# Attention with bucketed relative bias, then mixing and expert layers

A Trainium2 kernel in raw Bass, and a series of changes to it. Each change is traced through the code, then its result is given.

The attention block handles sixteen pairs of heads, and each engine runs its own program through `steady`: pair 0, a loop of four trips over three pairs, then pairs 13, 14 and 15. The operands `QO`, `KO`, `TT` and `VB` and the context buffer `CT` each hold three sets, and pair p uses set p % 3. Sync loads operands and stores context rows, Pool writes the step rows of `QO` (`steps`) and the value columns of `VB` (`values`), PE forms `scores`, `scores_T`, `band_T` and `values`, ACT takes exponentials and empties PSUM, and the Vector engine finds row maxima. Only semaphores order the engines: `b_ready` rises by 16 per pair, `pv_done` by 8, `a_used` by 32, and `steps_ready` and `vb_ready` by 2. A second block then runs mixing, norms and experts over four chunks.

## The inputs

The reference program's inputs, by name, type and shape:

~~~text
L0_attn_hidden_states: float32 [2, 1024, 128]
L0_attn_Wq: float32 [128, 128]
L0_attn_bq: float32 [128]
L0_attn_Wk: float32 [128, 128]
L0_attn_bk: float32 [128]
L0_attn_Wv: float32 [128, 128]
L0_attn_bv: float32 [128]
L0_attn_rel_bias: float32 [32, 16]
L0_ffn_W_r: float32 [128, 128]
L0_ffn_W_k: float32 [128, 128]
L0_ffn_W_v: float32 [128, 128]
L0_ffn_mu_r: float32 [128]
L0_ffn_mu_k: float32 [128]
L1_attn_lmlg: float32 [128]
L1_attn_theta: float32 [128]
L1_attn_last_conv_init: float32 [128]
L1_attn_ln_w: float32 [128]
L1_attn_ln_b: float32 [128]
L1_attn_w1: float32 [128, 512]
L1_attn_b1: float32 [512]
L1_attn_w2: float32 [512, 128]
L1_attn_b2: float32 [128]
L1_ffn_gate_w: float32 [8, 128]
L1_ffn_w1: float32 [8, 352, 128]
L1_ffn_w3: float32 [8, 352, 128]
L1_ffn_w2: float32 [8, 128, 352]
~~~

## The kernel

This version passes the check below. Parts that the changes do not touch are left out, as marked.

~~~python
import concourse.bass as bass
from concourse import mybir
from concourse.alu_op_type import AluOpType as ALU
from contextlib import ExitStack
import numpy as np
F32 = mybir.dt.float32
F32R = mybir.dt.float32r
U32 = mybir.dt.uint32
ACT = mybir.ActivationFunctionType
AX = mybir.AxisListType
B, S, D = 2, 1024, 128
H = 16
DH = D // H
NB = 32
NBLK = S // 128
PAIRS = B * H // 2
BAND = 32
EPS = 1e-5
DIAG, EDGE, STEP = 0, 256, 416
WCOLS = 544
ROW_STEP = 32
ROW_MAX = 46
ROWS = 48
VW = DH + 1
def buckets(n):
    n = np.maximum(n, 0)
    large = 16 + (np.log(np.maximum(n, 1).astype(np.float32) / np.float32(16)) / np.float32(np.log(2.0))
                  * np.float32(16)).astype(np.int32)
    return np.where(n < 16, n, np.minimum(large, NB - 1))
def bias_selectors():
    sel = np.zeros((NB, WCOLS), np.float32)
    for at, distances, base in ((DIAG, range(-127, 128), 0), (EDGE, range(1, 160), NB - 1), (STEP, [BAND] * 128, 0)):
        for c, n in enumerate(distances):
            sel[buckets(np.array(n)), at + c] += 1
            sel[base, at + c] -= 1
    return sel
def step_rows():
    rows = np.zeros((16, 2 * S + 2), np.float32)
    keys, queries, part = rows[:, :S], rows[:, S:2 * S], rows[:, 2 * S:]
    for r in range(1, NBLK):
        keys[2 * (r - 1):2 * r, :128 * r] = 1
        queries[2 * (r - 1):2 * r, 128 * r:128 * r + 128] = 1
    keys[14:16] = 1
    part[0:14:2, 0] = 1
    part[1:14:2, 1] = 1
    return rows
class Pair:
    def __init__(self, turn, r):
        self.turn, self.r = turn, r
        self.set = r % 3
        self.use = r // 3 + turn
    def __add__(self, n):
        return Pair(self.turn, self.r + n)
    @property
    def n(self):
        return self.turn * 3 + self.r
class Chain:
    def __init__(self, eng, sem, base=0):
        self.eng, self.sem, self.base, self.k = eng, sem, base, 0
    def mark(self, ins):
        self.k += 1
        return ins.then_inc(self.sem, 1)
    def settle(self):
        self.eng.wait_ge(self.sem, self.base + self.k)
AHEAD = 6
MAX_AT = 12
RING = 2 * 16 + 1
KB_BUFS = 4
def ring_slot(j, half):
    return 2 * j + half + (1 if j >= MAX_AT else 0)
def ring_use(slot):
    if slot == 2 * MAX_AT:
        return None
    return divmod(slot - (1 if slot > 2 * MAX_AT else 0), 2)
def attention_block(nc, ctx, io, X, CTXN, ID, later_loads, loaded):
    (x, Wq, bq, Wk, bk, Wv, bv, rel, ident_d, flip_d, sel_d, rows_d) = io
    def dram(name, shape):
        return nc.dram_tensor(name, shape, F32, kind="Internal").ap()
    QD, KD = dram("q_parts", (2, B * D, S)), dram("k_parts", (2, B * D, S))
    WD = dram("bias_vectors", (2 * H, 3, WCOLS))
    MD = dram("row_maxima", (PAIRS, 2, 2, S))
    CD = dram("context_rows", (PAIRS, 2, VW, S))
    def sb(name, shape, dt=F32):
        return ctx.enter_context(nc.sbuf_tensor("sb_" + name, shape, dt))
    def pb(name, shape):
        return ctx.enter_context(nc.psum_tensor(name, shape, F32))
    def sem(name):
        return ctx.enter_context(nc.semaphore(name))
    XT, XN = sb("xn_T", [128, B * S]), sb("xn", [128, 16, D])
    WQ, WK, WV = sb("wq", [D, D]), sb("wk", [D, D]), sb("wv", [D, D])
    BQ, BQS, BK, BV = sb("bq_col", [D, 1]), sb("bq_scaled", [D, 1]), sb("bk_col", [D, 1]), sb("bv_rows", [128, D])
    REL, SEL = sb("rel", [NB, 2 * H]), sb("sel", [NB, WCOLS])
    FLIP, FLIPR = sb("flip", [128, 128]), sb("flip_r", [128, 128], F32R)
    RW = sb("rows", [112, 2 * S + 2])
    SH, SL, STEPV = sb("step_high", [128, PAIRS]), sb("step_low", [128, PAIRS]), sb("step_values", [128, PAIRS])
    W3 = sb("bias_w", [2 * H, 3, WCOLS])
    VH = sb("v_by_pair", [128, PAIRS, NBLK, 16])
    ST, MV = sb("ln_stats", [128, 16, 6]), sb("ln_mv", [128, 16, 2])
    VE, RSTD, MHALF = sb("ln_ve", [128, 16]), sb("ln_rstd", [128, 16]), sb("minus_half", [128, 16])
    QO, KO = sb("q_operand", [128, 3, S], F32R), sb("k_operand", [128, 3, 2 * S], F32R)
    TT = sb("bias_tables", [128, 3, 2, 3, 160], F32R)
    VB = sb("v_operand", [128, 3, 2, NBLK, 32])
    P = sb("probs", [128, KB_BUFS, 2, S])
    QP, KP = (P[:, n, :, :].rearrange("p c (h t) -> p c h t", h=2) for n in range(2))
    QF, KF = (P[:, 2, n, :].rearrange("p (c t) -> p c t", c=2) for n in range(2))
    SC = sb("band_scores", [128, 2, 160])
    MX = sb("max_parts", [128, 3, 2, NBLK, 3])
    M, MHL, MR = sb("row_max", [128, 2, NBLK]), sb("max_hi_lo", [128, 2, 2, NBLK]), sb("max_rows", [32, 128])
    CT = sb("context_T", [128, 3, 512])
    CTT, SUMS = XT[:].rearrange("c (b t) -> c b t", b=B), XN[0:H].rearrange("h (b n) d -> h b (n d)", b=B)
    RS = sb("inv_sums", [128, 4, 64])
    PA = [pb(f"psA{n}", [128, 512]) for n in range(3)]
    PB = pb("psB", [128, 4 * 512])
    PV = pb("psV", [128, 512])
    names = ("w_in bias_in flip_in rows_in half_ready x_ve x_rstd xn_ready xt_psum xt_ready q_psum k_psum v_psum "
             "q_full k_full q_high0 k_high0 q_low0 k_low0 q_high1 k_high1 q_low1 k_low1 v_read bv_added w_psum w_copied w_parts w_out "
             "key_rows key_copies steps_ready step_value flip_ready vb_zero vb_ready a_ready a_used "
             "b_ready exp_done pv_done evac_done max_parts max_psum max_rows max_out max_in ctx_in "
             "ctx_psum inv_ready ctx_ready bq_scaled m_step own_v").split()
    s = {n: sem(n) for n in names}
    x_in = [sem(f"x_in{n}") for n in range(4)]
    qk_out = [sem(f"qk_out{n}") for n in range(4)]
    ops_in = [sem(f"ops_in{n}") for n in range(3)]
    ctx_out = [sem(f"ctx_out{n}") for n in range(3)]
    LOADS = 16 + 2
    def quarter(n):
        return PB[:, 512 * n:512 * n + 512]
    Q_BANKS = (quarter(0), quarter(3), quarter(0), quarter(3))
    K_BANKS = (quarter(1), PA[0][:], quarter(1), quarter(0))
    V_BANKS = (quarter(2), PA[1][:], quarter(2), quarter(1))
    x_v = x.rearrange("b (n p) d -> p (b n) d", p=128)
    def steady(eng, do_pair):
        do_pair(Pair(0, 0), first=True)
        with eng.Fori(0, 4) as i:
            for r in range(1, 4):
                do_pair(Pair(i, r))
        do_pair(Pair(0, 13))
        do_pair(Pair(0, 14), left=1)
        do_pair(Pair(0, 15), left=0)
    def next_tile(p, j, left):
        t = j + AHEAD
        if t < 16:
            return (p + 1, t) if left else (None, None)
        return (p + 2, t - 16) if left == 2 else (None, None)
    def tile_at(t):
        return 1 - t % 2, t // 2
    def score_bank(t, half):
        j = t - AHEAD if t >= AHEAD else t + 16 - AHEAD
        return PA[ring_slot(j, half) % 3]
    block = ctx.enter_context(nc.Block())
    @block.sync
    def _(sp):
        for n in range(3):
            sp.sem_inc(ctx_out[n], 64)
        for c in range(4):
            sp.dma_start(X[:, 4 * c:4 * c + 4, :], x_v[:, 4 * c:4 * c + 4, :]).then_inc(x_in[c], 16)
        for w, d in ((ID, ident_d), (WQ, Wq), (WK, Wk), (WV, Wv), (BQ, bq.rearrange("(p o) -> p o", o=1)),
                     (BK, bk.rearrange("(p o) -> p o", o=1))):
            sp.dma_start(w[:, :], d).then_inc(s["w_in"], 16)
        sp.dma_start(FLIP[:], flip_d).then_inc(s["flip_in"], 16)
        sp.dma_start(BV[:], bv.partition_broadcast(128)).then_inc(s["flip_in"], 16)
        sp.wait_ge(s["key_rows"], 2)
        for a in range(2):
            rows = slice(64 * a + ROW_STEP, 64 * a + ROWS)
            sp.dma_start(KO[rows, 1:3, :].bitcast(F32), KO[rows, 0:1, :].bitcast(F32).to_broadcast([16, 2, 2 * S])
                         ).then_inc(s["key_copies"], 16)
        sp.wait_ge(s["w_parts"], 2)
        sp.dma_start(WD[:], W3[:]).then_inc(s["w_out"], 16)
        def parts_out(c):
            b, half = c // 2, c % 2
            for dst, src, high, low in ((QD, QP, f"q_high{b}", f"q_low{b}"), (KD, KP, f"k_high{b}", f"k_low{b}")):
                for part, done in ((0, high), (1, low)):
                    sp.wait_ge(s[done], half + 1)
                    sp.dma_start(dst[part, b * D:b * D + D, half * 512:half * 512 + 512],
                                 src[:, c % 2, part, :]).then_inc(qk_out[c], 16)
        def load(p):
            q, k = QO[:, p.set, :].bitcast(F32), KO[:, p.set, :].bitcast(F32)
            for a in range(2):
                at = p.n * (16 * S) + a * DH * S
                for n, (qpart, kpart) in enumerate(((0, 0), (0, 1), (1, 0), (1, 1))):
                    rows = slice(64 * a + DH * n, 64 * a + DH * n + DH)
                    sp.dma_start(q[rows], bass.AP(QD.tensor, at + qpart * (B * D * S), [[S, DH], [1, S]])
                                 ).then_inc(ops_in[p.set], 16)
                    sp.dma_start(k[rows].rearrange("d (c t) -> d c t", c=2),
                                 bass.AP(KD.tensor, at + kpart * (B * D * S), [[S, DH], [0, 2], [1, S]])
                                 ).then_inc(ops_in[p.set], 16)
        def load_tables(p):
            t = TT[:, p.set, :, :, :].bitcast(F32).rearrange("p h a c -> p (h a) c")
            for at, seg, n in ((0, DIAG, 128), (128, EDGE, 32)):
                sp.dma_start(t[:, :, at:at + n], bass.AP(WD.tensor, p.n * (2 * 3 * WCOLS) + seg,
                                                         [[1, 128], [WCOLS, 6], [1, n]])).then_inc(ops_in[p.set], 16)
        def maxima(p):
            sp.wait_ge(s["max_rows"], p.n + 1)
            sp.dma_start(MD.rearrange("n a h (t q) -> n (a h t) q", q=128)[bass.ds(p.n, 1)]
                         .rearrange("o r q -> (o r) q"), MR[:]).then_inc(s["max_out"], 16)
            sp.wait_ge(s["max_out"], p.n * 16 + 16)
            for a in range(2):
                sp.dma_start(QO[64 * a + ROW_MAX:64 * a + ROWS, p.set, :].bitcast(F32),
                             MD[bass.ds(p.n, 1), :, a, :].rearrange("o r t -> (o r) t")).then_inc(s["max_in"], 16)
        def context_out(p):
            sp.wait_ge(s["evac_done"], p.n + 1)
            for a in range(2):
                for half in range(2):
                    g = 32 * (2 * a + half)
                    sp.dma_start(CD[bass.ds(p.n, 1), a, :, half * 512:half * 512 + 512]
                                 .rearrange("o c t -> (o c) t"), CT[g:g + VW, p.set, :]).then_inc(ctx_out[p.set], 16)
        def context_in(b):
            at = b * (H * VW * S)
            sp.dma_start(CTT[:, b, :], bass.AP(CD.tensor, at, [[VW * S, H], [S, DH], [1, S]])
                         ).then_inc(s["ctx_in"], 16)
            sp.dma_start(SUMS[:, b, :], bass.AP(CD.tensor, at + DH * S, [[VW * S, H], [1, S]])
                         ).then_inc(s["ctx_in"], 16)
        parts_out(0)
        sp.wait_ge(s["w_out"], 16)
        load_tables(Pair(0, 0))
        parts_out(1)
        for c in range(2):
            sp.wait_ge(qk_out[c], 64)
        load(Pair(0, 0))
        load(Pair(0, 1))
        load_tables(Pair(0, 1))
        parts_out(2)
        parts_out(3)
        for c in range(2, 4):
            sp.wait_ge(qk_out[c], 64)
        maxima(Pair(0, 0))
        def do_pair(p, first=False, left=2):
            if left == 2:
                if not first:
                    sp.wait_ge(s["b_ready"], p.n * 16)
                load(p + 2)
                load_tables(p + 2)
            if not first:
                context_out(p + -1)
            if left:
                maxima(p + 1)
        steady(sp, do_pair)
        for n in range(3):
            sp.wait_ge(ctx_out[n], 64 + 64 * 5)
        context_in(0)
        context_out(Pair(0, 15))
        sp.wait_ge(ctx_out[0], 64 + 64 * 6)
        context_in(1)
    @block.gpsimd
    def _(pool):
        pool.memset(MHALF[:], -0.5).then_inc(s["half_ready"], 1)
        pool.memset(VB[:], 0.0).then_inc(s["vb_zero"], 1)
        pool.wait_ge(s["vb_zero"], 1)
        pool.memset(VB[:, :, :, :, DH:DH + 1], 1.0).then_inc(s["vb_zero"], 1)
        pool.wait_ge(s["half_ready"], 1)
        for b in range(B):
            pool.wait_ge(s["x_ve"], b + 1)
            tiles = slice(NBLK * b, NBLK * b + NBLK)
            pool.tensor_tensor(RSTD[:, tiles], VE[:, tiles], MHALF[:, tiles], ALU.pow).then_inc(s["x_rstd"], 1)
        def steps(p):
            for a in range(2):
                rows = slice(64 * a + ROW_STEP, 64 * a + ROWS)
                pool.tensor_tensor(QO[rows, p.set, :], RW[rows, S:2 * S],
                                   STEPV[rows, bass.ds(p.n, 1)].to_broadcast([16, S]), ALU.mult
                                   ).then_inc(s["steps_ready"], 1)
        def values(p):
            for a in range(2):
                pool.tensor_copy(VB[:, p.set, a, :, 0:DH],
                                 VH[:, bass.ds(p.n, 1), :, a * DH:a * DH + DH].rearrange("p o n c -> p (o n) c")
                                 ).then_inc(s["vb_ready"], 1)
        pool.wait_ge(s["x_rstd"], 2)
        pool.wait_ge(s["vb_zero"], 2)
        pool.wait_ge(s["step_value"], 1)
        steps(Pair(0, 0))
        pool.wait_ge(s["steps_ready"], 2)
        for c in (2, 3):
            for n, (full, parts, ready, high, low) in enumerate(((QF, QP, "q_full", "q_high1", "q_low1"),
                                                                 (KF, KP, "k_full", "k_high1", "k_low1"))):
                pool.wait_ge(s[ready], c + 1)
                pool.wait_ge(s[high], c - 1)
                if n == 0:
                    pool.wait_ge(qk_out[c % 2], 64)
                pool.tensor_tensor(parts[:, c % 2, 1, :].bitcast(F32R), full[:, c % 2, :], parts[:, c % 2, 0, :],
                                   ALU.subtract).then_inc(s[low], 1)
        pool.wait_ge(s["q_low1"], 2)
        pool.wait_ge(s["k_low1"], 2)
        steps(Pair(0, 1))
        pool.wait_ge(s["v_read"], 4)
        pool.wait_ge(s["steps_ready"], 4)
        values(Pair(0, 0))
        pool.wait_ge(s["flip_in"], 32)
        pool.wait_ge(s["xn_ready"], 16)
        pool.tensor_tensor(X[:], X[:], BV[:].rearrange("p (o d) -> p o d", o=1).to_broadcast([128, 16, D]), ALU.add
                           ).then_inc(s["bv_added"], 1)
        for dst, src in later_loads:
            pool.dma_start(dst, src).then_inc(loaded, 16)
        def do_pair(p, first=False, left=2):
            if not first:
                pool.wait_ge(s["b_ready"], p.n * 16)
            if left == 2:
                if first:
                    pool.wait_ge(s["bv_added"], 1)
                pool.wait_ge(s["vb_ready"], p.n * 2 + 2)
                steps(p + 2)
                pool.wait_ge(s["steps_ready"], p.n * 2 + 6)
            if left:
                values(p + 1)
        steady(pool, do_pair)
    @block.scalar
    def _(act):
        act.dma_start(SEL[:], sel_d).then_inc(s["bias_in"], 16)
        for n in range(2):
            act.dma_start(REL[:, H * n:H * n + H], rel).then_inc(s["bias_in"], 16)
        for a in range(2):
            act.dma_start(RW[64 * a + ROW_STEP:64 * a + ROWS, :], rows_d).then_inc(s["rows_in"], 16)
        act.wait_ge(s["rows_in"], 32)
        for a in range(2):
            rows = slice(64 * a + ROW_STEP, 64 * a + ROWS)
            nc.scalar.copy(KO[rows, 0, :].rearrange("r (c t) -> r c t", c=2),
                           RW[rows, 0:S].rearrange("r (o t) -> r o t", o=1).to_broadcast([16, 2, S])
                           ).then_inc(s["key_rows"], 1)
        act.wait_ge(s["w_psum"], 1)
        nc.scalar.copy(W3[:, 0, 0:512], PA[0][0:2 * H, :])
        nc.scalar.copy(W3[:, 0, 512:WCOLS], PA[1][0:2 * H, 0:WCOLS - 512]).then_inc(s["w_copied"], 1)
        act.wait_ge(s["w_in"], 16 * 6)
        nc.scalar.activation(BQS[:], BQ[:], ACT.Identity, scale=DH ** -0.5).then_inc(s["bq_scaled"], 1)
        for c in range(4):
            act.wait_ge(s["xt_psum"], c + 1)
            nc.scalar.copy(XT[:, 512 * c:512 * c + 512], PV[:]).then_inc(s["xt_ready"], 1)
            act.wait_ge(s["bq_scaled"], 1)
            for bank, full, parts, bias, scale, psum, ready, high, low in (
                    (Q_BANKS[c], QF, QP, BQS, DH ** -0.5, "q_psum", "q_full", "q_high1", "q_low0"),
                    (K_BANKS[c], KF, KP, BK, 1.0, "k_psum", "k_full", "k_high1", "k_low0")):
                act.wait_ge(s[psum], c + 1)
                if c >= 2:
                    act.wait_ge(s[low], c - 1)
                    act.wait_ge(qk_out[c % 2], 64)
                    nc.scalar.activation(parts[:, c % 2, 0, :].bitcast(F32R), bank, ACT.Identity, bias=bias[:, 0:1],
                                         scale=scale).then_inc(s[high], 1)
                nc.scalar.activation(full[:, c % 2, :], bank, ACT.Identity, bias=bias[:, 0:1], scale=scale
                                     ).then_inc(s[ready], 1)
            act.wait_ge(s["v_psum"], c + 1)
            b, half = c // 2, c % 2
            nc.scalar.copy(VH[:, 8 * b:8 * b + 8, 4 * half:4 * half + 4, :].rearrange("p m n c -> p n m c"),
                           V_BANKS[c].rearrange("p (n m c) -> p n m c", n=4, m=8)).then_inc(s["v_read"], 1)
        def max_copy(p):
            act.wait_ge(s["max_psum"], p.n + 1)
            act.wait_ge(s["max_out"], p.n * 16)
            nc.scalar.copy(MR[:], PA[2 * MAX_AT % 3][0:32, 0:128]).then_inc(s["max_rows"], 1)
        def evacuate(p):
            act.wait_ge(s["pv_done"], p.n * NBLK + NBLK)
            act.wait_ge(ctx_out[p.set], p.use * 64 + 64)
            nc.scalar.copy(CT[:, p.set, :], PV[:]).then_inc(s["evac_done"], 1)
        max_copy(Pair(0, 0))
        def do_pair(p, first=False, left=2):
            for j in range(2 * NBLK):
                kb, a = j // 2, j % 2
                act.wait_ge(s["b_ready"], p.n * 16 + (j + 1))
                if a == 0 and not (first and kb < KB_BUFS):
                    act.wait_ge(s["pv_done"], p.n * NBLK + (kb - KB_BUFS + 1))
                nc.scalar.activation(P[:, kb % KB_BUFS, a, :], PB[:, 1024 * a:1024 * a + 1024],
                                     ACT.Exp).then_inc(s["exp_done"], 1)
                if j == 2 and not first:
                    evacuate(p + -1)
                if j == MAX_AT - 1 and left:
                    max_copy(p + 1)
        steady(act, do_pair)
        evacuate(Pair(0, 15))
    @block.tensor
    def _(pe):
# ... lines 366 to 373 left out
        def project(c):
            pe.wait_ge(s["xn_ready"], 4 * c + 4)
            if c == 0:
                pe.wait_ge(s["w_in"], 16 * 6)
            else:
                pe.wait_ge(s["xt_ready"], c)
            for n in range(4):
# ... lines 381 to 398 left out
            ins.then_inc(s["v_psum"], 1)
        def free_bank(turn, slot):
            before, p = slot - 3, turn
            if before < 0:
                before, p = before + RING, turn + -1
            use = ring_use(before)
            if use is None:
                pe.wait_ge(s["max_rows"], p.n + 2)
                return
            used = p.n * 32 + (32 + 2 * (use[0] + AHEAD) + use[1] + 1)
            pe.wait_ge(s["a_used"], used)
        def scores(turn, j, p, t, half, fresh=False):
            a, qb = tile_at(t)
            if t == 0 and half == 0:
                pe.wait_ge(ops_in[p.set], p.use * (16 * LOADS) + 16 * LOADS)
                pe.wait_ge(s["steps_ready"], p.n * 2 + 2)
            slot = ring_slot(j, half)
            if not fresh:
                free_bank(turn, slot)
            at = 128 * qb + 128 + 512 * half
            nc.tensor.matmul(PA[slot % 3][:], QO[64 * a:64 * a + ROWS, p.set, 128 * qb:128 * qb + 128],
                             KO[64 * a:64 * a + ROWS, p.set, at:at + 512], start=True, stop=True
                             ).then_inc(s["a_ready"], 1)
        def scores_T(p, j, half, first):
            kb, a = j // 2, j % 2
            if half == 0 and not (first and j < 2):
                pe.wait_ge(s["exp_done"], p.n * 16 + (j - 1))
            lo = half * 512
            c0, c1 = max(lo, 128 * kb), min(lo + 512, 128 * kb + 160)
            nc.tensor.matmul(PB[:, 1024 * a + lo:1024 * a + lo + 512],
                             KO[64 * a:64 * a + ROWS, p.set, 128 * kb:128 * kb + 128],
                             QO[64 * a:64 * a + ROWS, p.set, lo:lo + 512], start=True, stop=c0 >= c1)
        def band_T(p, j):
            kb, a = j // 2, j % 2
            for half in range(2):
                lo = half * 512
                c0, c1 = max(lo, 128 * kb), min(lo + 512, 128 * kb + 160)
                if c0 < c1:
                    for part in (1, 2):
                        ins = nc.tensor.matmul(PB[:, 1024 * a + c0:1024 * a + c1], FLIPR[:],
                                               TT[:, p.set, a, part, c0 - 128 * kb:c1 - 128 * kb],
                                               start=False, stop=part == 2)
            ins.then_inc(s["b_ready"], 1)
        def values(p, kb):
            pe.wait_ge(s["exp_done"], p.n * 16 + (2 * kb + 2))
            if kb == 0:
                pe.wait_ge(s["vb_ready"], p.n * 2 + 2)
                if p.r:
                    pe.wait_ge(s["evac_done"], p.n)
            for a in range(2):
                for half in range(2):
                    g = 32 * (2 * a + half)
                    ins = nc.tensor.matmul(PV[g:g + 32, :], VB[:, p.set, a, kb, :],
                                           P[:, kb % KB_BUFS, a, half * 512:half * 512 + 512],
                                           start=kb == 0, stop=kb == NBLK - 1, tile_position=(0, g))
            ins.then_inc(s["pv_done"], 1)
        def max_transpose(turn, p, last=False):
            if not last:
                free_bank(turn, 2 * MAX_AT)
            pe.wait_ge(s["max_parts"], p.n + 1)
            nc.tensor.transpose(PA[2 * MAX_AT % 3][0:32, 0:128], MHL[:].rearrange("p a h t -> p (a h t)"), ID[:]
                                ).then_inc(s["max_psum"], 1)
        project(0)
        project(1)
        project(2)
        pe.wait_ge(s["flip_ready"], 1)
        pe.wait_ge(s["key_copies"], 32)
        pe.wait_ge(s["key_rows"], 2)
        pe.wait_ge(s["step_value"], 1)
        pe.wait_ge(s["k_full"], 2)
        pe.wait_ge(s["v_read"], 2)
        for t in range(16 + AHEAD):
            turn, j = (Pair(0, -2), t + 16 - AHEAD) if t < AHEAD else (Pair(0, -1), t - AHEAD)
            if t == 2:
                project(3)
            if t == AHEAD + MAX_AT:
                max_transpose(Pair(0, -1), Pair(0, 0))
            for half in range(2):
                scores(turn, j, Pair(0, t // 16), t % 16, half, fresh=2 * t + half < 3)
        pe.wait_ge(s["v_read"], 4)
        pe.wait_ge(s["q_full"], 4)
        pe.wait_ge(s["k_full"], 4)
        def do_pair(p, first=False, left=2):
            for j in range(2 * NBLK):
                if j == 0:
                    pe.wait_ge(s["max_in"], p.n * 32 + 32)
                if j == MAX_AT and left:
                    max_transpose(p, p + 1, last=left == 1)
                q, t = next_tile(p, j, left)
                for half in range(2):
                    scores_T(p, j, half, first)
                    if q:
                        scores(p, j, q, t, half)
                band_T(p, j)
                if j == 1 and not first:
                    values(p + -1, NBLK - 1)
                if j % 2 and j >= 3:
                    values(p, (j - 3) // 2)
        steady(pe, do_pair)
        values(Pair(0, 15), NBLK - 1)
        pe.wait_ge(s["ctx_in"], 32 * B)
        pe.wait_ge(s["evac_done"], 16)
        for d in range(4):
            for b in range(B):
                for n in range(2):
# ... lines 504 to 514 left out
    def _(dve):
        own = Chain(dve, s["own_v"])
        for b in range(B):
            tiles = range(NBLK * b, NBLK * b + NBLK)
            for n in tiles:
                if n % 4 == 0:
# ... lines 521 to 528 left out
        def normed(b):
            dve.wait_ge(s["x_rstd"], b + 1)
            for n in range(NBLK * b, NBLK * b + NBLK):
                nc.vector.tensor_scalar(XN[:, n, :], X[:, n, :], MV[:, n, 0:1], RSTD[:, n:n + 1],
                                        ALU.subtract, ALU.mult).then_inc(s["xn_ready"], 1)
# ... lines 534 to 564 left out
        def reversed_table(p, a, c0, c1):
            view = TT[:, p.set, a, 0, 159 - c0:160 - c0].bitcast(F32)
            return bass.AP(view.tensor, view.offset, [list(view.ap[0]), [-1, c1 - c0]])
        def tile_max(p, t):
            a, qb = tile_at(t)
            if t == 0:
                dve.wait_ge(ops_in[p.set], p.use * (16 * LOADS) + 16 * LOADS)
            mx = MX[:, p.set, a, qb, :]
            dve.wait_ge(s["a_ready"], p.n * 32 + (2 * t + 1))
            nc.vector.tensor_reduce(mx[:, 0:1], score_bank(t, 0)[:], AX.X, ALU.max).then_inc(s["a_used"], 1)
            ps, edge = score_bank(t, 1), 0 if qb else BAND
            if t > 1 or p.r:
                dve.wait_ge(s["a_used"], p.n * 32 + 2 * (t - 1))
# ... lines 578 to 581 left out
        def pair_max(p):
            dve.wait_ge(s["a_used"], p.n * 32 + 32)
            nc.vector.tensor_reduce(M[:], MX[:, p.set, :, :, :], AX.X, ALU.max).then_inc(s["m_step"], 1)
            if p.r:
                dve.wait_ge(s["max_psum"], p.n)
            dve.wait_ge(s["m_step"], p.n * 2 + 1)
            nc.vector.tensor_scalar(MHL[:, 0, :, :].bitcast(F32R), M[:], -1.0, None, ALU.mult
                                    ).then_inc(s["m_step"], 1)
            dve.wait_ge(s["m_step"], p.n * 2 + 2)
            nc.vector.scalar_tensor_tensor(MHL[:, 1, :, :].bitcast(F32R), M[:], -1.0, MHL[:, 0, :, :],
                                           ALU.mult, ALU.subtract).then_inc(s["max_parts"], 1)
        for t in range(16):
            tile_max(Pair(0, 0), t)
        pair_max(Pair(0, 0))
        for t in range(AHEAD):
            tile_max(Pair(0, 1), t)
        def do_pair(p, first=False, left=2):
            for j in range(2 * NBLK):
                q, t = next_tile(p, j, left)
                if q:
                    tile_max(q, t)
                    if t == 15:
                        pair_max(q)
# ... lines 605 to 617 left out
FF = 512
NE, HID = 8, 352
MROWS = (128, 128, 96)
CH = 4
PARTS = 3 * NE
AT = {"norm1": 2, "transpose1": 3, "mix_prev": 4, "mix_now": 5, "k_r": 6, "square": 6, "v": 7, "channel_out": 8,
      "stats2": 8, "norm2": 9, "norm3": 11, "spiral1": 11, "spiral2": 14, "stats4": 14, "norm4": 17,
      "transpose2": 18, "hidden1": 19, "hidden2": 20, "mlp_out": 21, "x3": 21, "norm5": 22, "transpose3": 23}
def tail_weights(nc, ctx, w):
    def sb(name, shape):
        return ctx.enter_context(nc.sbuf_tensor("wt_" + name, shape, F32))
# ... lines 629 to 644 left out
def tail_block(nc, ctx, t, n_loads, loaded, ident, X, CTXN, out):
    def sb(name, shape, dt=F32):
        return ctx.enter_context(nc.sbuf_tensor("t_" + name, shape, dt))
    def pb(name):
        return ctx.enter_context(nc.psum_tensor(name, [128, 512], F32))
# ... lines 650 to 652 left out
    s = {n: ctx.enter_context(nc.semaphore("t_" + n)) for n in names}
    X1, X2, X3, XN = sb("x1", [128, 4, D]), sb("x2", [128, 4, D]), sb("x3", [128, 4, D]), sb("xn", [128, 4, D])
    ST, MV, VE, RSTD = sb("st", [128, 4, 6]), sb("mv", [128, 4, 2]), sb("ve", [128, 4]), sb("rstd", [128, 4])
    MHALF, HOLD = sb("mhalf", [128, 4]), sb("hold", [128, 3])
    XNT = sb("xnt", [128, 2, 257])
    MU1 = sb("mu1", [128, 2])
    XR, XK = sb("xr", [128, 2, 256]), sb("xk", [128, 2, 256])
    KR, KA, RS = sb("kr", [128, 512]), sb("ka", [128, 512]), sb("rs", [128, 4, D])
    A, HH, U, Y, ACC = (sb(n, [128, 4, D]) for n in ("a", "h", "u", "y", "acc"))
    H2T, HIDT, XMT = sb("h2t", [128, 512]), sb("hidt", [128, 4, 512]), sb("xmt", [128, 512])
    XMH, XML = sb("xm_high", [128, 512], F32R), sb("xm_low", [128, 512], F32R)
    HIGH = {n: sb(n + "_high", [D, NE, HID], F32R) for n in ("w1", "w3")}
    LOW = {n: sb(n + "_low", [D, NE, HID], F32R) for n in ("w1", "w3")}
# ... lines 666 to 668 left out
    DL, EX, SM, RW, EW = (sb(n, [128, 4]) for n in ("dl", "ex", "sm", "rw", "ew"))
    E1, E2, G = sb("e1", [128, 4, NE]), sb("e2", [128, 4, NE]), sb("g", [128, 4, NE])
    SU, HM = sb("su", [128, 2, 512]), sb("hm", [128, 2, 3, 512])
    OUT = sb("out", [128, 4, D])
    PU, PVV, PY = [pb("pu0"), pb("pu1")], [pb("pv0"), pb("pv1")], [pb("py0"), pb("py1")]
    R0, R1 = pb("pr0"), pb("pr1")
    LMLG, THETA, INIT, LNW, LNB, B2 = (t["rows"][:, n, :] for n in range(6))
    def wide(row):
        return row.rearrange("p (o d) -> p o d", o=1).to_broadcast([128, 4, D])
    def wide2(row):
        return row.rearrange("p (o d) -> p o d", o=1).to_broadcast([128, 2, D])
    NORMS = 5
    out_v = out.rearrange("b (n p) d -> p b n d", p=128)
    block = ctx.enter_context(nc.Block())
    def run(eng, before, part, after):
        for k in range(PARTS):
            part(-1, k, False, True)
        before(0)
        with eng.Fori(0, CH - 1) as c:
# ... lines 688 to 691 left out
        for k in range(PARTS):
            part(CH - 1, k, True, False)
        after(CH - 1)
    @block.sync
    def _(sp):
        with sp.Fori(0, CH) as c:
            sp.wait_ge(s["added"], c * NE + (NE + 2))
            for b in range(B):
                sp.dma_start(out_v[:, b, bass.ds(2 * c, 2), :], OUT[:, 2 * b:2 * b + 2, :]).then_inc(s["stored"], 16)
        sp.wait_ge(s["stored"], CH * 32 + 16)
    @block.gpsimd
    def _(pool):
        pool.memset(MHALF[:], -0.5).then_inc(s["half"], 1)
        pool.wait_ge(s["half"], 1)
        def rstd(c, n):
            pool.wait_ge(s["ve"], c * NORMS + (n + 1))
            pool.tensor_tensor(RSTD[:], VE[:], MHALF[:], ALU.pow).then_inc(s["rstd"], 1)
        def chunk(c, first=False):
            for n in range(4):
                rstd(c, n)
                if first and n == 0:
                    for m, w in enumerate(("w1", "w3")):
                        pool.wait_ge(s["w_high"], m + 1)
                        pool.tensor_tensor(LOW[w][:], t[w][:], HIGH[w][:].bitcast(F32), ALU.subtract
                                           ).then_inc(s["w_low"], 1)
            pool.wait_ge(s["y_done"], c + 1)
            pool.tensor_tensor(ACC[:], X2[:], Y[:], ALU.add).then_inc(s["own_p"], 1)
            pool.wait_ge(s["own_p"], c + 1)
            pool.tensor_tensor(ACC[:], ACC[:], wide(B2), ALU.add).then_inc(s["acc_done"], 1)
            rstd(c, 4)
        chunk(0, first=True)
        with pool.Fori(1, CH) as c:
            chunk(c)
    @block.scalar
    def _(act):
        act.wait_ge(loaded, 16 * n_loads)
        nc.scalar.activation(W1[:], LMLG, ACT.Exp).then_inc(s["gamma"], 1)
        act.wait_ge(s["gamma"], 1)
        nc.scalar.activation(W2[:], W1[:], ACT.Exp, scale=-1.0).then_inc(s["gamma"], 1)
        act.wait_ge(s["angle"], 1)
        nc.scalar.activation(W5[:], W4[:], ACT.Sin, scale=float(2 * np.pi)).then_inc(s["cosine"], 1)
        for w in ("w1", "w3"):
            nc.scalar.copy(HIGH[w][:], t[w][:]).then_inc(s["w_high"], 1)
        def part(c, k, moe, pre):
            if moe:
                n = c * PARTS + (k + 1)
                rows = MROWS[k % 3]
                act.wait_ge(s["up_u"], n)
                act.wait_ge(s["hm"], n)
                nc.scalar.activation(SU[0:rows, k % 2, :], PU[k % 2][0:rows, :], ACT.Silu).then_inc(s["silu"], 1)
            if pre:
                d = c + 1
                if k == AT["transpose1"]:
                    act.wait_ge(s["t1"], d + 1)
                    act.wait_ge(s["mixed"], d)
                    nc.scalar.copy(XNT[:, :, 1:257], R0[:].rearrange("p (b t) -> p b t", b=2)).then_inc(s["xnt"], 1)
                if k == AT["k_r"]:
                    act.wait_ge(s["k_psum"], d + 1)
                    nc.scalar.activation(KR[:], R0[:], ACT.Relu).then_inc(s["relu"], 1)
                    act.wait_ge(s["r_psum"], d + 1)
                    nc.scalar.activation(RS[:].rearrange("p g d -> p (g d)"), R1[:], ACT.Sigmoid).then_inc(s["sig"], 1)
                if k == AT["transpose2"]:
                    act.wait_ge(s["t2"], d + 1)
                    nc.scalar.copy(H2T[:], R1[:]).then_inc(s["h2t"], 1)
                if k in (AT["hidden1"], AT["hidden2"]):
                    for m in (0, 1) if k == AT["hidden1"] else (2, 3):
                        act.wait_ge(s["up_hid"], d * 4 + (m + 1))
                        if m == 0:
                            act.wait_ge(s["l2_psum"], d)
                        nc.scalar.activation(HIDT[:, m, :], (R0, R1)[m % 2][:], ACT.Silu, bias=t["b1"][:, m:m + 1]
                                             ).then_inc(s["hid"], 1)
        def to_experts(c):
            act.wait_ge(s["t3"], c + 1)
            nc.scalar.copy(XMT[:], R1[:]).then_inc(s["xmt"], 1)
            act.wait_ge(s["gap"], c + 1)
            nc.scalar.activation(EX[:], DL[:], ACT.Exp).then_inc(s["gap_exp"], 1)
        act.sem_inc(s["silu"], 2)
        run(act, to_experts, part, lambda c: None)
    @block.tensor
    def _(pe):
        pe.wait_ge(loaded, 16 * n_loads)
        def transpose4(src, dst, done):
            for g in range(4):
                ins = nc.tensor.transpose(dst[:, 128 * g:128 * g + 128], src[:, g, :], ident[:])
            ins.then_inc(done, 1)
        def down(c, e):
            pe.wait_ge(s["hm"], c * PARTS + (3 * e + 3 + 2))
            pe.wait_ge(s["added"], c * NE + (e + 1))
            for g in range(4):
                for m, rows in enumerate(MROWS):
                    ins = nc.tensor.matmul(PY[e % 2][:, 128 * g:128 * g + 128],
                                           HM[0:rows, e % 2, m, 128 * g:128 * g + 128], t["w2"][0:rows, e, m, :],
                                           start=m == 0, stop=m == 2)
            ins.then_inc(s["down"], 1)
        def up(bank, w, e, m):
            rows = MROWS[m]
            high, low = (x[:, e, 128 * m:128 * m + rows] for x in (HIGH[w], LOW[w]))
            for n, (a, b) in enumerate(((high, XMH), (low, XMH), (high, XML))):
                ins = nc.tensor.matmul(bank[0:rows, :], a, b[:], start=n == 0, stop=n == 2)
            return ins
        def part(c, k, moe, pre):
# ... lines 793 to 803 left out
            if pre:
# ... lines 805 to 827 left out
                if k in (AT["hidden1"], AT["hidden2"]):
                    for m in (0, 1) if k == AT["hidden1"] else (2, 3):
                        if m == 0:
                            pe.wait_ge(s["h2t"], d + 1)
# ... lines 832 to 845 left out
        def after(c):
            down(c, NE - 1)
        def to_experts(c):
            pe.wait_ge(s["w_low"], 2)
            pe.wait_ge(s["xmt"], c + 1)
            for g in range(4):
                ins = nc.tensor.matmul(R0[:, 8 * g:8 * g + 8], XMT[:, 128 * g:128 * g + 128], t["gate"][:],
                                       start=True, stop=True)
            ins.then_inc(s["logits"], 1)
        run(pe, to_experts, part, after)
    @block.vector
    def _(dve):
        V = nc.vector
        dve.sem_inc(s["hm"], 2)
        dve.sem_inc(s["added"], 2)
        dve.sem_inc(s["stored"], 16)
        dve.wait_ge(loaded, 16 * n_loads)
        own = Chain(dve, s["own_c"])
# ... lines 864 to 867 left out
        ROUND = float(1.5 * 2 ** 23)
# ... lines 869 to 886 left out
        PRE_MARKS, ROUTE_MARKS = 59, 18
        def stats(ch, src):
            for g in range(4):
                ch.mark(V.bn_stats(ST[:, g, :], src[:, g, :]))
            ch.settle()
            V.memset(HOLD[:, 2:3], 0.0)
            for g in range(4):
                ch.mark(V.bn_aggr(MV[:, g, :], ST[:, g, :]))
            ch.settle()
            V.tensor_scalar(VE[:], MV[:, :, 1], EPS, None, ALU.add).then_inc(s["ve"], 1)
        def normed(c, n, src, dst):
            dve.wait_ge(s["rstd"], c * NORMS + (n + 1))
            for g in range(4):
                ins = V.tensor_scalar(dst[:, g, :], src[:, g, :], MV[:, g, 0:1], RSTD[:, g:g + 1],
                                      ALU.subtract, ALU.mult)
            return ins
        pres = {}
        def pre_step(d, k):
# ... lines 905 to 907 left out
            if k == 0:
                for b in range(B):
                    ch.mark(V.tensor_tensor(X1[:, 2 * b:2 * b + 2, :], X[:, bass.ds(NBLK * b + 2 * d, 2), :],
                                            CTXN[:, b, bass.ds(2 * d, 2), :], ALU.add))
                ch.settle()
# ... lines 913 to 1022 left out
        def add_expert(c, e):
            dve.wait_ge(s["down"], c * NE + (e + 1))
            if e:
                dve.wait_ge(s["added"], c * NE + (e + 2))
            else:
                dve.wait_ge(s["stored"], c * 32 + 16)
            for g in range(4):
                ins = V.scalar_tensor_tensor(OUT[:, g, :], PY[e % 2][:, 128 * g:128 * g + 128], G[:, g, e:e + 1],
                                             (OUT if e else X3)[:, g, :], ALU.mult, ALU.add)
            ins.then_inc(s["added"], 1)
        def part(c, k, moe, pre):
# ... lines 1034 to 1045 left out
            if pre:
                pre_step(c + 1, k)
            if not moe and k == AT["norm1"]:
                spiral_constants()
        def after(c):
            add_expert(c, NE - 2)
            add_expert(c, NE - 1)
        run(dve, gates, part, after)
        assert pres["n"] == PRE_MARKS, pres["n"]
def program(nc, a, out):
    ctx = ExitStack()
    with ctx:
        X = ctx.enter_context(nc.sbuf_tensor("x", [128, B * NBLK, D], F32))
        CTXN = ctx.enter_context(nc.sbuf_tensor("context", [128, B, NBLK, D], F32))
        ID = ctx.enter_context(nc.sbuf_tensor("sb_ident", [128, 128], F32))
        loaded = ctx.enter_context(nc.semaphore("loaded"))
# ... lines 1062 to 1067 left out
def kernel(**inputs):
# ... lines 1069 to 1086 left out
    arrays = {f"in_{n}": _np.ascontiguousarray(a) for n, a in arrays.items()}
    nc = _bacc.Bacc("TRN2", target_bir_lowering=False, num_devices=1)
    aps = {n[3:]: nc.dram_tensor(n, a.shape, _mybir.dt.from_np(a.dtype), kind="ExternalInput").ap()
           for n, a in arrays.items()}
    out = nc.dram_tensor("out", (B, S, D), F32, kind="ExternalOutput").ap()
# ... lines 1092 to 1095 left out
~~~

## The check

Each version is built for the chip and then run in the instruction-level simulator with its race detector on. The run must end, and the outputs must be finite and agree with the reference within bounds. A version can fail by a data race (a PSUM bank conflict among them), a semaphore race, a deadlock, NaN or inf, wrong values, a read of memory that it has not written, or a refusal by the build. The simulator fills memory that was never written with NaN and refuses most reads of bytes that still belong to an earlier tile.

## Change 1, to the kernel above

~~~diff
--- before.py
+++ after.py
@@ -290,8 +290,6 @@
         for dst, src in later_loads:
             pool.dma_start(dst, src).then_inc(loaded, 16)
         def do_pair(p, first=False, left=2):
-            if not first:
-                pool.wait_ge(s["b_ready"], p.n * 16)
             if left == 2:
                 if first:
                     pool.wait_ge(s["bv_added"], 1)
@@ -299,6 +297,8 @@
                 steps(p + 2)
                 pool.wait_ge(s["steps_ready"], p.n * 2 + 6)
             if left:
+                if not first:
+                    pool.wait_ge(s["pv_done"], (p.n - 1) * NBLK)
                 values(p + 1)
         steady(pool, do_pair)
     @block.scalar
~~~

The change removes the Pool engine's `b_ready` wait at the head of `do_pair` and adds a `pv_done` wait just before `values(p + 1)`. Two things are to be checked: whether `values(p + 1)` writes its `VB` set only after pair p-2's matmuls have read it, and whether `steps(p + 2)` writes its `QO` rows only after pair p-1's `scores_T` matmuls have read them.

Pool's `values(p + 1)` writes `VB` set `(p + 1) % 3`, which pair p-2 read before. Each PE `values(p, kb)` call adds one to `pv_done`, eight per pair, so `(p.n - 1) * NBLK` stands for every call of pairs 0 to p-2. At p = 14 it is 104 and includes pair 12. The `VB` rewrite is ordered.

`steps(p + 2)` stands ahead of that wait in Pool's program. At p = 1 it writes rows 32 to 47 and 96 to 111 of `QO` set 0 for pair 3. The waits just before it, `steps_ready` at 6 and `vb_ready` at 4, are on counts that Pool itself raises. The last Pool wait that follows PE work is `v_read` at 4, ACT's copy after `project(3)`; the `xn_ready` count of 16 is one that `project(3)` itself awaits.

PE calls `project(3)` at `t == 2` of its opening loop. Its `scores` matmuls at t = 3 then read `QO[0:48, 0, 128:256]`, and pair 0's `scores_T` come later still. Nothing holds Pool's write behind those reads, so the two engines race on `QO`.

Verdict: it fails with a data race.

Result: the version failed with a data race.

~~~text
RaceCondition: Single-core race (core 0)
WRITE(sb_q_operand) without proper synchronization with prior op READ(sb_q_operand) which is PE instruction #52, but this WRITE is only synchronized with PE instructions through #48.
Prior Instruction I-1357 :  PE Matmult wait:S[a_used]>=5 out=[dt.float32@psA1_set:[[512, 128], [1, 512]]] in=[dt.float32r@sb_k_operand_set+768:[[6144, 48], [1, 512]], dt.float32r@sb_q_operand_set+128:[[3072, 48], [1, 128]]] start_tensor_calc=True stop_tensor_calc=True tile_size=(64, 128) tile_position=(0, 0)  update:S[a_ready]++1
Current Instruction I-578 :  PL TensorTensor out=[dt.float32r@sb_q_operand_set+98304:[[3072, 16], [1, 1024]]] in=[dt.float32@sb_rows_set+66624:[[2050, 16], [1, 1024]], dt.float32@sb_step_values_set:R[Pool_tmp_583][[16, 16], [0, 1024]]] op=AluOpType.mult  update:S[steps_ready]++1
~~~

## Change 2, to the kernel above

~~~diff
--- before.py
+++ after.py
@@ -115,7 +115,7 @@
     names = ("w_in bias_in flip_in rows_in half_ready x_ve x_rstd xn_ready xt_psum xt_ready q_psum k_psum v_psum "
              "q_full k_full q_high0 k_high0 q_low0 k_low0 q_high1 k_high1 q_low1 k_low1 v_read bv_added w_psum w_copied w_parts w_out "
              "key_rows key_copies steps_ready step_value flip_ready vb_zero vb_ready a_ready a_used "
-             "b_ready exp_done pv_done evac_done max_parts max_psum max_rows max_out max_in ctx_in "
+             "b_ready exp_done pv_done evac_done max_parts max_psum max_rows max_out max_in ctx_out ctx_in "
              "ctx_psum inv_ready ctx_ready bq_scaled m_step own_v").split()
     s = {n: sem(n) for n in names}
     x_in = [sem(f"x_in{n}") for n in range(4)]
@@ -290,15 +290,17 @@
         for dst, src in later_loads:
             pool.dma_start(dst, src).then_inc(loaded, 16)
         def do_pair(p, first=False, left=2):
-            if not first:
-                pool.wait_ge(s["b_ready"], p.n * 16)
             if left == 2:
                 if first:
                     pool.wait_ge(s["bv_added"], 1)
+                else:
+                    pool.wait_ge(s["b_ready"], p.n * 16)
                 pool.wait_ge(s["vb_ready"], p.n * 2 + 2)
                 steps(p + 2)
                 pool.wait_ge(s["steps_ready"], p.n * 2 + 6)
             if left:
+                if not first:
+                    pool.wait_ge(s["pv_done"], (p.n - 1) * NBLK)
                 values(p + 1)
         steady(pool, do_pair)
     @block.scalar
~~~

The change moves Pool's `b_ready` wait into the `left == 2` branch, adds a `pv_done` wait before `values(p + 1)`, and adds the name `ctx_out` to the semaphore list. Two things are to be checked: whether `pv_done` at `(p.n - 1) * NBLK` covers every earlier read of the `VB` set being rewritten, and whether every non-first `steps(p + 2)` follows the last `scores_T` read of its `QO` set.

PE's `values` raises `pv_done` on the last of its four matmuls, once per `kb`, eight times per pair. The wait is 8 at p = 2 and 104 at p = 14, which is all calls of pairs 0 to p-2. `values(p + 1)` rewrites set `(p + 1) % 3`, read earlier by pairs p-2, p-5 and so on, all inside that count. The Trainium skill, page "TensorE: Matmul & The Clock Gate", states that matmuls complete in program order, so the count covers every matmul before it.

In `do_pair`, `steps` runs only under `left == 2`, for p = 0 to 13. At p = 0 it fills set 2, which no pair has used. For p = 1 to 13 the `else` waits for `b_ready` at `p.n * 16`. `band_T` raises that once per j, after that j's two `scores_T` matmuls, so the count includes j = 15 of pair p-1, the previous user of set `(p + 2) % 3`. That pair's `scores` were issued earlier, in PE's opening loop or in the bodies of pairs p-3 and p-2.

The new name only adds an entry to `s`; `context_out`, `evacuate` and Sync's final waits index the list `ctx_out`.

Verdict: it passes the check.

Result: the version passed the check.

## Change 3, on top of change 2

This one passes the check and is taken as given; later changes start from it.

~~~diff
--- before.py
+++ after.py
@@ -115,7 +115,7 @@
     names = ("w_in bias_in flip_in rows_in half_ready x_ve x_rstd xn_ready xt_psum xt_ready q_psum k_psum v_psum "
              "q_full k_full q_high0 k_high0 q_low0 k_low0 q_high1 k_high1 q_low1 k_low1 v_read bv_added w_psum w_copied w_parts w_out "
              "key_rows key_copies steps_ready step_value flip_ready vb_zero vb_ready a_ready a_used "
-             "b_ready exp_done pv_done evac_done max_parts max_psum max_rows max_out max_in ctx_out ctx_in "
+             "b_ready exp_done pv_done evac_done max_parts max_psum max_rows max_out max_in ctx_in "
              "ctx_psum inv_ready ctx_ready bq_scaled m_step own_v").split()
     s = {n: sem(n) for n in names}
     x_in = [sem(f"x_in{n}") for n in range(4)]
~~~

## Change 4, on top of change 3

~~~diff
--- before.py
+++ after.py
@@ -290,6 +290,8 @@
         for dst, src in later_loads:
             pool.dma_start(dst, src).then_inc(loaded, 16)
         def do_pair(p, first=False, left=2):
+            if not first:
+                pool.wait_ge(s["b_ready"], p.n * 16)
             if left == 2:
                 if first:
                     pool.wait_ge(s["bv_added"], 1)
~~~

The change adds a Pool wait on `b_ready` for `p.n * 16` at the head of `do_pair` for every pair but the first, keeping the later `b_ready` and `pv_done` waits. Two things are to be checked: whether `b_ready` can reach that count before Pool issues `steps(p + 2)` and `values(p + 1)`, and whether the three waits together cover all earlier reads of the `QO` and `VB` sets rewritten.

`band_T` raises `b_ready` 16 times per pair, so the head wait needs PE's bodies 0 to p-1. In body p-1, for p up to 14, PE issues `scores` at t = 0 for pair p+1 when j = 10 and waits for `steps_ready` at 2p + 4. Pool raised that with `steps(p + 1)` in its own body p-1. `values(p-1, 0)` waits for `vb_ready` at 2p, raised when Pool copied pair p-1's values, before its body p-1. Everything PE needs from Pool thus precedes the head wait in Pool's program. The wait that the version it starts from lacks is 224 at p = 14 and 240 at p = 15, and PE raises 256 in all.

`steps(p + 2)` rewrites the `QO` set of pair p-1, and `p.n * 16` includes `band_T` at j = 15 of that pair, after its last `scores_T`. The inner `else` asks for the same count and passes at once.

`values(p + 1)` rewrites the `VB` set of pair p-2, whose last call is issued at j = 1 of pair p-1. `pv_done` at `(p.n - 1) * NBLK` counts exactly through that call: 104 at p = 14, through pair 12.

Verdict: it passes the check.

Result: the version passed the check.
